# A change to a kernel

A Trainium2 kernel in raw Bass for eight cores. Each change is traced through the code before it is run; then its result is given, and at the end why.

## The inputs

The reference program's inputs, by name, type and shape, before any split over the cores:

~~~text
dense_ctx: float32 [512, 16]
ids: int32 [512, 39]
tbl_0: float32 [125000, 16]
tbl_1: float32 [1000, 16]
tbl_2: float32 [125000, 16]
tbl_3: float32 [125000, 16]
tbl_4: float32 [125000, 16]
tbl_5: float32 [125000, 16]
tbl_6: float32 [1250, 16]
tbl_7: float32 [1250, 16]
tbl_8: float32 [12500, 16]
tbl_9: float32 [1250, 16]
tbl_10: float32 [1000, 16]
tbl_11: float32 [12500, 16]
tbl_12: float32 [125000, 16]
tbl_13: float32 [125000, 16]
tbl_14: float32 [1000, 16]
tbl_15: float32 [1250, 16]
tbl_16: float32 [12500, 16]
tbl_17: float32 [1000, 16]
tbl_18: float32 [125000, 16]
tbl_19: float32 [12500, 16]
tbl_20: float32 [125000, 16]
tbl_21: float32 [125000, 16]
tbl_22: float32 [125000, 16]
tbl_23: float32 [125000, 16]
tbl_24: float32 [1000, 16]
tbl_25: float32 [125000, 16]
tbl_26: float32 [1000, 16]
tbl_27: float32 [12500, 16]
tbl_28: float32 [125000, 16]
tbl_29: float32 [12500, 16]
tbl_30: float32 [1250, 16]
tbl_31: float32 [1250, 16]
tbl_32: float32 [1000, 16]
tbl_33: float32 [1250, 16]
tbl_34: float32 [1250, 16]
tbl_35: float32 [12500, 16]
tbl_36: float32 [1250, 16]
tbl_37: float32 [12500, 16]
tbl_38: float32 [1250, 16]
W_top1: float32 [400, 512]
b_top1: float32 [512]
W_top2: float32 [512, 256]
b_top2: float32 [256]
W_top3: float32 [256, 1]
L0_rec_W0: float32 [128, 1521]
L0_rec_b0: float32 [128]
L0_rec_W1: float32 [128, 4992]
L0_rec_b1: float32 [128]
L0_rec_W2: float32 [128, 4992]
L0_rec_b2: float32 [128]
~~~

## The kernel

This version passes the check below. Parts that the changes do not touch are left out, as marked.

~~~python
from contextlib import ExitStack
import numpy as np
import concourse.bass as bass
from concourse import mybir
ALU = mybir.AluOpType
ACT = mybir.ActivationFunctionType
AX_X = mybir.AxisListType.X
F32 = mybir.dt.float32
F32R = mybir.dt.float32r
I32 = mybir.dt.int32
CORES = 8
P = 128
BANK = 512
BATCH, F, D = 512, 39, 16
H = 128
B = BATCH // CORES
TILE_B = P // D
TILES = B // TILE_B
SINGLES = 2
GATHERS = 3
GATHER_F = F // GATHERS
ROWS = TILE_B * GATHER_F
GROUP = P // F
GROUP_ROWS = GROUP * F
GROUPS = (TILES - SINGLES) // GROUP
GROUP_AT = SINGLES * GATHERS
NGATHER = GROUP_AT + GROUPS * TILE_B
UNITS = SINGLES + GROUPS
def unit_of(t):
    return t if t < SINGLES else SINGLES + (t - SINGLES) // GROUP
def tiles_of(u):
    first = u if u < SINGLES else SINGLES + (u - SINGLES) * GROUP
    return first, first + (1 if u < SINGLES else GROUP)
def gathers_of(u):
    first = u * GATHERS if u < SINGLES else GROUP_AT + (u - SINGLES) * TILE_B
    return first, first + (GATHERS if u < SINGLES else TILE_B)
NDELTA = (F + 1) // 2
PAIRS = NDELTA * F
CHUNK_DELTAS = P // F
PAIR_ROWS = CHUNK_DELTAS * F
PAIR_CHUNKS = -(-NDELTA // CHUNK_DELTAS)
PAD_PAIRS = PAIR_CHUNKS * PAIR_ROWS
QUAD_PARTS = [[(0, 2), (2, 4), (4, PAIR_CHUNKS)], [(0, 4), (4, PAIR_CHUNKS)]]
WRAPPED = F + NDELTA - 1
WRAPPED_ROWS = F + PAIR_CHUNKS * CHUNK_DELTAS - 1
JC = BANK // H
CHUNKS = -(-F // JC)
FIELDS = [list(range(c * JC, min(F, c * JC + JC))) for c in range(CHUNKS)]
VBANKS = 5
LAST_G2_BANK = (TILES * CHUNKS - VBANKS) % VBANKS
ACT_CHUNKS = [[1, 3, 5, 7, 9]] * (TILES - 1) + [[0, 2, 4, 6]]
DVE_CHUNKS = [[c for c in range(CHUNKS) if c not in a] for a in ACT_CHUNKS]
NPROD = max(len(a) for a in ACT_CHUNKS)
G2_FIRST = 12
G2_FIELDS = [(0, G2_FIRST), (G2_FIRST, F + 1)]
FE = F + 1
K_TOP = 3
N1, N2 = 512, 256
M1, M2 = N1 // P, N2 // P
WIDE = 96
COL_B0, COL_B2, COL_BT1 = 0, 1, 2
COL_BT2 = COL_BT1 + M1
COL_WT3 = COL_BT2 + M2
NCOLS = COL_WT3 + M2
CONST_IDENT, CONST_TILE = 0, P
CONST_BSEL = CONST_TILE + TILE_B
CONST_JSEL = CONST_BSEL + TILE_B
CONST_FOLD = CONST_JSEL + GATHER_F
NCONST = CONST_FOLD + WIDE
X0_AT = PAIR_CHUNKS * P
SIDE_X1, SIDE_G2 = 0, P
TURN_AT = 0
FORM_AT = {0: 4, 3: 1}
FIRST_AT = {(0, 9): 2, (1, 6): 3, (2, 4): 4, (3, 4): 5, (4, 4): 6, (5, 4): 7}
Z1_AT = 5
PRODUCTS_AT = [0, 8] + [6] * (TILES - 2)
G2_AT = 9
LAYER0_FROM = [2, 4] + [2] * (TILES - 2)
LAYER0_PARTS = [range(0, 3), range(3, 5), range(5, 7)]
SPREAD_IN = {2: 2, 4: 3}
W2_FROM = 1
W1_AHEAD = [2] * 4 + [4] * (CHUNKS - 4)
B1_AT = 4
WARM = [16, 4, 1, 0]
GATHER_STEPS = [0, 3, 6, TILE_B]
def w2_chunks(t):
    c = 2 * (t - W2_FROM)
    return (c, c + 1) if 0 <= c < CHUNKS else ()
def parts_done(t, n):
    return sum(len(QUAD_PARTS[u]) for u in range(t)) + n
def x0_done(u):
    return 2 * min(u, SINGLES) + max(u - SINGLES, 0) + 1
def dve_chunk(t, c):
    return c in DVE_CHUNKS[t]
def sums_done(t, c):
    before = sum(len(FIELDS[x]) for u in range(t) for x in DVE_CHUNKS[u])
    return before + sum(len(FIELDS[x]) for x in DVE_CHUNKS[t] if x <= c)
def muls_done(t, k):
    before = sum(len(FIELDS[x]) for u in range(t) for x in ACT_CHUNKS[u])
    return before + sum(len(FIELDS[x]) for x in ACT_CHUNKS[t][:k + 1])
def partials_done(t, i):
    return sum(len(ACT_CHUNKS[u]) + 1 for u in range(t)) + i
def build_program():
    return bass.Bass("TRN2", target_bir_lowering=False)
def bass_dlrm(nc, table, index, consts, cols, w0, b1, w1, w2, dense, wt1_h, wt1_d, wt2_h, y):
    ctx = ExitStack()
    with ctx:
        def sb(name, shape, dt=F32):
            return ctx.enter_context(nc.sbuf_tensor(name, shape, dt))
        def sem(name):
            return ctx.enter_context(nc.semaphore(name))
        index_raw = sb("index_raw", [GROUP_ROWS, 2, NGATHER], I32)
        row_of = sb("row_of", [GROUP_ROWS, NGATHER], I32)
        const_sb = sb("const_sb", [P, NCONST])
        col_sb = sb("col_sb", [P, NCOLS])
        ident = const_sb[:, CONST_IDENT:CONST_IDENT + P]
        tile_mask = const_sb[:, CONST_TILE:CONST_TILE + TILE_B]
        sample_mask = const_sb[0:ROWS, CONST_BSEL:CONST_BSEL + TILE_B]
        parts_fold = const_sb[:, CONST_FOLD:CONST_FOLD + WIDE]
        field_select = const_sb[0:ROWS, CONST_JSEL:CONST_JSEL + GATHER_F]
        b1_row = sb("b1_row", [P, H])
        emb = sb("emb", [GROUP_ROWS, NGATHER, D])
# ... lines 123 to 128 left out
        x0_rows = nc.dram_tensor("x0_rows", (TILES - SINGLES, WRAPPED_ROWS, P), F32, kind="Internal").ap()
# ... lines 130 to 132 left out
        w_raw = sb("w_raw", [P, F * H])
        w1_hi = sb("w1_hi", [P, F * H], F32R)
        w1_lo = sb("w1_lo", [P, F * H], F32R)
        w2_parts = sb("w2_parts", [P, 2, F * H], F32R)
        x1_hi = sb("x1_hi", [P, TILES, P], F32R)
        x1_lo = sb("x1_lo", [P, TILES, P], F32R)
        acc = sb("acc", [P, 2, 2 * H])
        prod = sb("prod", [P, NPROD, JC * H])
        partial = sb("partial", [P, 2, JC * H])
        x2 = sb("x2", [P, 2, H])
        g2_parts = sb("g2_parts", [P, FE, 2, B], F32R)
        z2 = sb("z2", [P, WIDE])
        b0_x16 = sb("b0_x16", [P, 1])
        b2_x16 = sb("b2_x16", [P, 1])
        z1_raw = sb("z1_raw", [P, B])
        z1 = sb("z1", [P, WIDE])
        z3_parts = sb("z3_parts", [2 * B, 2 * H])
        z3 = sb("z3", [P, WIDE])
        dense_sb = sb("dense_sb", [D, WIDE])
        wt1 = sb("wt1", [P, K_TOP, N1])
# ... lines 153 to 157 left out
        v = ctx.enter_context(nc.psum_tensor("v", [P, VBANKS, BANK], F32))
        quad_ps = ctx.enter_context(nc.psum_tensor("quad_ps", [P, 2 * BANK], F32))
        side = ctx.enter_context(nc.psum_tensor("side", [P, BANK], F32))
        x0_ps = [v[:, VBANKS - 1, 0:F] if u == 1 else quad_ps[:, X0_AT:X0_AT + GROUP_ROWS] for u in range(UNITS)]
        def quad_part_ps(t, a, b):
            if t == 0 and a < QUAD_PARTS[0][0][1]:
                return v[0:PAIR_ROWS, 1, a * P:b * P]
            return quad_ps[0:PAIR_ROWS, a * P:b * P]
        idle_ps = v[:, 0, 0:P]
        pair_first = quad_ps[0:PAIR_ROWS, BANK:BANK + P]
        x1_ps = [side[:, SIDE_X1:SIDE_X1 + P] if t < SINGLES else quad_ps[:, 0:P] for t in range(TILES)]
        g2_ps = [side[:, SIDE_G2:SIDE_G2 + TILE_B * FE]] * (TILES - 1) + [v[:, LAST_G2_BANK, 0:TILE_B * FE]]
        h1_ps = [quad_ps[:, (c // 2) * BANK + (c % 2) * WIDE:][:, 0:WIDE] for c in range(M1)]
        z3_parts_ps, z3_ps = v[:, (LAST_G2_BANK + 1) % VBANKS, 0:2 * H], side[:, 0:WIDE]
        h2_ps = [v[:, (LAST_G2_BANK + 2 + c) % VBANKS, 0:WIDE] for c in range(M2)]
        y_ps = v[0:1, (LAST_G2_BANK + 2 + M2) % VBANKS, 0:WIDE]
        s_index, s_const, s_cols, s_b1, s_w0 = (sem(n) for n in ("s_index", "s_const", "s_cols", "s_b1", "s_w0"))
        s_w1 = [sem(f"s_w1_{c}") for c in range(CHUNKS)]
        s_w2 = [sem(f"s_w2_{c}") for c in range(0, CHUNKS, 2)]
        s_top, s_out = sem("s_top"), sem("s_out")
        s_field = [[sem(f"s_field{u}_{n}") for n in range(GATHERS)] for u in range(SINGLES)]
        s_gathered = [sem(f"s_gathered{u}") for u in range(SINGLES, UNITS)]
# ... lines 180 to 183 left out
        s_zeros = sem("s_zeros")
        s_w0_sum = sem("s_w0_sum")
        s_w1_hi, s_w1_lo = sem("s_w1_hi"), sem("s_w1_lo")
        s_w2_hi = sem("s_w2_hi")
        s_w2_lo_pool, s_w2_lo_dve = sem("s_w2_lo_pool"), sem("s_w2_lo_dve")
        s_scaled = sem("s_scaled")
        s_emb_spread = sem("s_emb_spread")
        s_x0_ps = sem("s_x0_ps")
# ... lines 192 to 197 left out
        s_quad_rows = sem("s_quad_rows")
# ... lines 199 to 206 left out
        s_partial = sem("s_partial")
        s_x2 = sem("s_x2")
        s_g2_ps = sem("s_g2_ps")
        s_g2_hi, s_g2_lo = sem("s_g2_hi"), sem("s_g2_lo")
        s_g2_last_hi = sem("s_g2_last_hi")
        s_z2 = sem("s_z2")
        s_z1_full = sem("s_z1_full")
        s_z3_parts_ps, s_z3_parts = sem("s_z3_parts_ps"), sem("s_z3_parts")
        s_z3_ps, s_z3 = sem("s_z3_ps"), sem("s_z3")
        s_h1_ps, s_h2_ps, s_y_ps = sem("s_h1_ps"), sem("s_h2_ps"), sem("s_y_ps")
        s_h1_act, s_h1_dve, s_h2_act, s_h2_dve = (sem(n) for n in ("s_h1_act", "s_h1_dve", "s_h2_act", "s_h2_dve"))
        s_y = sem("s_y")
        def chunk_cols(c):
            return slice(FIELDS[c][0] * H, (FIELDS[c][-1] + 1) * H)
        block = ctx.enter_context(nc.Block())
        @block.sync
        def _(sp):
            sp.dma_start(index_raw[:, :, :], index).then_inc(s_index, 16)
            sp.dma_start(const_sb[:, :], consts).then_inc(s_const, 16)
            sp.dma_start(w0_raw[:, :, :], w0).then_inc(s_w0, 16)
            sp.dma_start(col_sb[:, :], cols).then_inc(s_cols, 16)
            for c in range(CHUNKS):
                if c >= W1_AHEAD[c]:
                    sp.wait_ge(s_w1[c - W1_AHEAD[c]], 16)
                if c == B1_AT:
                    sp.dma_start(b1_row[:, :], b1.broadcast_to([P, H])).then_inc(s_b1, 16)
                sp.dma_start(w_raw[:, chunk_cols(c)], w1[:, chunk_cols(c)]).then_inc(s_w1[c], 16)
            def lay_w2(c):
                a, b = FIELDS[c][0] * H, (FIELDS[c + 1][-1] + 1) * H
                sp.wait_ge(s_w1_lo, c + 2)
                sp.dma_start(w_raw[:, a:b], w2[:, a:b]).then_inc(s_w2[c // 2], 16)
            def lay_rows(t):
                u = unit_of(t)
                row = (t - tiles_of(u)[0]) * F
                g, h = gathers_of(u)
                sp.wait_ge(s_gathered[u - SINGLES], 16 * TILE_B)
                for at, n in ((0, F), (F, WRAPPED_ROWS - F)):
                    sp.dma_start(x0_rows[t - SINGLES, at:at + n, :].rearrange("j (g d) -> j g d", d=D),
                                 emb[row:row + n, g:h, :]).then_inc(s_x0_rows[t - SINGLES], 16)
            def lay_pairs(t):
                rows = x0_rows[t - SINGLES, :, :]
                sp.wait_ge(s_x0_rows[t - SINGLES], 32)
                if t - 2 >= SINGLES:
                    sp.wait_ge(s_quad_rows, t - 1 - SINGLES)
                else:
                    sp.wait_ge(s_w0_sum, 1)
                for e in range(CHUNK_DELTAS):
                    second = bass.AP(tensor=rows.tensor, offset=rows.offset + e * P,
                                     ap=[[P, F], [CHUNK_DELTAS * P, PAIR_CHUNKS], [1, P]])
                    sp.dma_start(pair_second[e * F:(e + 1) * F, t % 2, :].rearrange("j (c p) -> j c p", p=P),
                                 second).then_inc(s_pairs[t - SINGLES], 16)
# ... lines 258 to 276 left out
        def _(pool):
            def gather(u, first=0, end=None):
                a, b = gathers_of(u)
                rows = ROWS if u < SINGLES else GROUP_ROWS
                for g in range(a + first, b if end is None else a + end):
                    nc.gpsimd.indirect_dma_start(
                        emb[0:rows, g, :], None, table,
                        bass.IndirectOffsetOnAxis(row_of[0:rows, g:g + 1], 0)).then_inc(
                            s_field[u][g - a] if u < SINGLES else s_gathered[u - SINGLES], 16)
            def spread_x0(t):
                pool.wait_ge(s_x0, x0_done(t))
                pool.wait_ge(s_ready, 1)
                nc.gpsimd.tensor_tensor(
                    spread[:, t, :, 0:F], tile_mask.unsqueeze(2).broadcast_to([P, TILE_B, F]),
                    x0[:, t, 0:F].unsqueeze(1).broadcast_to([P, TILE_B, F]), ALU.mult).then_inc(s_spread, 1)
            def sum_products(t):
                into, last = partial[:, t % 2, :], len(ACT_CHUNKS[t]) - 1
                for k in range(1, last + 1):
                    w = len(FIELDS[ACT_CHUNKS[t][k]]) * H
                    if k > 1:
                        pool.wait_ge(s_partial, partials_done(t, k - 1))
                    elif t >= 2:
                        pool.wait_ge(s_x2, t - 1)
                    pool.wait_ge(s_mul, muls_done(t, k))
                    nc.gpsimd.tensor_tensor(into[:, 0:w], prod[:, 0, 0:w] if k == 1 else into[:, 0:w],
                                            prod[:, k, 0:w], ALU.add).then_inc(s_partial, 1)
                pool.wait_ge(s_partial, partials_done(t, last))
                nc.gpsimd.tensor_tensor(into[:, 0:2 * H], into[:, 0:2 * H], into[:, 2 * H:4 * H],
                                        ALU.add).then_inc(s_partial, 1)
            def finish_x2(t):
                into = partial[:, t % 2, :]
                pool.wait_ge(s_partial, partials_done(t, len(ACT_CHUNKS[t])))
                if t < TILES - 1:
                    pool.wait_ge(s_sum, sums_done(t, CHUNKS))
                    nc.gpsimd.tensor_tensor(into[:, 0:2 * H], into[:, 0:2 * H], acc[:, t % 2, :],
                                            ALU.add).then_inc(s_partial, 1)
                    pool.wait_ge(s_partial, partials_done(t + 1, 0))
                if t >= 2:
                    pool.wait_ge(s_g2_ps, t - 1)
                nc.gpsimd.tensor_tensor(x2[:, t % 2, :], into[:, 0:H], into[:, H:2 * H], ALU.add).then_inc(s_x2, 1)
            def w2_low(c):
                pool.wait_ge(s_w2_hi, c + 1)
                nc.gpsimd.tensor_tensor(w2_parts[:, 1, chunk_cols(c)], w_raw[:, chunk_cols(c)],
                                        w2_parts[:, 0, chunk_cols(c)].bitcast(F32), ALU.subtract).then_inc(s_w2_lo_pool, 1)
            for one in (z1, z2, z3, dense_sb):
                nc.gpsimd.memset(one[:, B:WIDE], 0.0)
            for several in (h1, h2):
                ins = nc.gpsimd.memset(several[:, :, B:WIDE], 0.0)
            ins.then_inc(s_zeros, 1)
            pool.wait_ge(s_index, 16)
            nc.gpsimd.tensor_tensor(row_of[:, :], index_raw[:, 0, :], index_raw[:, 1, :], ALU.add).then_inc(s_row_of, 1)
            pool.wait_ge(s_row_of, 1)
            for u in range(UNITS - 1):
                gather(u)
            pool.wait_ge(s_const, 16)
            for t in range(TILES):
                if t < SINGLES:
                    spread_x0(t)
                if t < len(GATHER_STEPS) - 1:
                    gather(UNITS - 1, GATHER_STEPS[t], GATHER_STEPS[t + 1])
                if t > 0 and w2_chunks(t - 1):
                    w2_low(w2_chunks(t - 1)[0])
                sum_products(t)
                finish_x2(t)
        @block.scalar
        def _(act):
            def w1_high(c):
                act.wait_ge(s_w1[c], 16)
                nc.scalar.activation(w1_hi[:, chunk_cols(c)], w_raw[:, chunk_cols(c)], ACT.Copy).then_inc(s_w1_hi, 1)
            def copy_x0(u):
                a, b = tiles_of(u)
                formed = x0_ps[u][:, 0:(b - a) * F].rearrange("p (t j) -> p t j", j=F)
                act.wait_ge(s_x0_ps, u + 1)
                nc.scalar.activation(x0[:, a:b, 0:F], formed, ACT.Copy).then_inc(s_x0, 1)
                if u < SINGLES:
                    nc.scalar.activation(x0[:, a:b, F:WRAPPED], formed[:, :, 0:WRAPPED - F], ACT.Copy).then_inc(s_x0, 1)
            def spread_part(u, n):
                a, b = tiles_of(u)
                if n == 0:
                    act.wait_ge(s_ready, 1)
                    act.wait_ge(s_x0, x0_done(u))
                nc.scalar.activation(spread[:, a:b, n, 0:F], x0[:, a:b, 0:F], ACT.Copy,
                                     scale=tile_mask[:, n:n + 1]).then_inc(s_spread_group, 1)
            def copy_quad(t):
                for part, (a, b) in enumerate(QUAD_PARTS[t]):
                    act.wait_ge(s_quad_ps, parts_done(t, part + 1))
                    nc.scalar.activation(quad[:, t % 2, a * P:b * P], quad_part_ps(t, a, b), ACT.Copy).then_inc(s_quad, 1)
            def x1_high(t):
                if t == 0:
                    act.wait_ge(s_cols, 16)
                act.wait_ge(s_x1_ps, t + 1)
                nc.scalar.activation(x1_hi[:, t, :], x1_ps[t], ACT.Identity,
                                     bias=col_sb[:, COL_B0:COL_B0 + 1]).then_inc(s_x1_hi, 1)
            def products(t, c):
                k = ACT_CHUNKS[t].index(c)
                act.wait_ge(s_v, t * CHUNKS + c + 1)
                if t > 0:
                    act.wait_ge(s_partial, partials_done(t - 1, max(k, 1)))
                for x, j in enumerate(FIELDS[c]):
                    nc.scalar.activation(prod[:, k, x * H:(x + 1) * H],
                                         v[:, (t * CHUNKS + c) % VBANKS, x * H:(x + 1) * H],
                                         ACT.Copy, scale=x0[:, t, j:j + 1]).then_inc(s_mul, 1)
            def g2_high(t):
                act.wait_ge(s_g2_ps, t + 1)
                nc.scalar.activation(g2_parts[:, :, 0, t * TILE_B:(t + 1) * TILE_B],
                                     g2_ps[t].rearrange("p (b j) -> p j b", b=TILE_B), ACT.Copy).then_inc(s_g2_hi, 1)
            def w2_high(c):
                act.wait_ge(s_w2[c // 2], 16)
                nc.scalar.activation(w2_parts[:, 0, chunk_cols(c)], w_raw[:, chunk_cols(c)], ACT.Copy).then_inc(s_w2_hi, 1)
            act.wait_ge(s_const, 16)
            nc.scalar.activation(choose[:, :, :, :], ident[0:GROUP_ROWS, 0:GROUP_ROWS].rearrange(
                "r (t j) -> r t j", j=F).unsqueeze(2).broadcast_to([GROUP_ROWS, GROUP, CHUNK_DELTAS, F]),
                ACT.Copy).then_inc(s_choose, 1)
            for c in range(2):
                w1_high(c)
# ... lines 392 to 400 left out
            nc.scalar.mul(b0_x16[:, :], col_sb[:, COL_B0:COL_B0 + 1], float(D)).then_inc(s_scaled, 1)
            nc.scalar.mul(b2_x16[:, :], col_sb[:, COL_B2:COL_B2 + 1], float(D)).then_inc(s_scaled, 1)
            for t in range(TILES):
                for c in range(CHUNKS):
# ... lines 405 to 411 left out
                        x1_high(t + 1)
                    if not dve_chunk(t, c):
                        products(t, c)
                    if c == 8:
                        for e in w2_chunks(t):
                            w2_high(e)
                    if (t, c) == (TILES - 1, Z1_AT):
                        act.wait_ge(s_z1, TILES)
                        act.wait_ge(s_scaled, 2)
                        nc.scalar.activation(z1[:, 0:B], z1_raw[:, :], ACT.Identity,
                                             bias=b0_x16[:, 0:1]).then_inc(s_z1_full, 1)
                if t > 0:
                    g2_high(t - 1)
            act.wait_ge(s_z3_parts_ps, 1)
            nc.scalar.activation(z3_parts[:, :], z3_parts_ps, ACT.Copy).then_inc(s_z3_parts, 1)
            act.wait_ge(s_z3_ps, 1)
            nc.scalar.activation(z3[:, 0:B], z3_ps[:, 0:B], ACT.Identity, bias=b2_x16[:, 0:1]).then_inc(s_z3, 1)
            act.wait_ge(s_h1_ps, 1)
            for c in range(M1 // 2):
                nc.scalar.activation(h1[:, c, 0:B], h1_ps[c][:, 0:B], ACT.Relu,
                                     bias=col_sb[:, COL_BT1 + c:COL_BT1 + c + 1]).then_inc(s_h1_act, 1)
            act.wait_ge(s_h2_ps, 1)
            nc.scalar.activation(h2[:, 0, 0:B], h2_ps[0][:, 0:B], ACT.Relu, bias=col_sb[:, COL_BT2:COL_BT2 + 1]).then_inc(s_h2_act, 1)
            act.wait_ge(s_y_ps, 1)
            nc.scalar.activation(y_row[:, :], y_ps[:, 0:B], ACT.Copy).then_inc(s_y, 1)
        @block.vector
        def _(dve):
            def w1_low(c):
                dve.wait_ge(s_w1_hi, c + 1)
                nc.vector.tensor_tensor(w1_lo[:, chunk_cols(c)], w_raw[:, chunk_cols(c)], w1_hi[:, chunk_cols(c)].bitcast(F32),
                                        ALU.subtract).then_inc(s_w1_lo, 1)
            def spread_emb(t):
                if t == 0:
                    dve.wait_ge(s_const, 16)
                for n in range(GATHERS):
                    dve.wait_ge(s_field[t][n], 16)
                    nc.vector.tensor_tensor(
                        emb_spread[:, t, n, :, :],
                        emb[0:ROWS, t * GATHERS + n, :].unsqueeze(1).broadcast_to([ROWS, TILE_B, D]),
                        sample_mask.unsqueeze(2).broadcast_to([ROWS, TILE_B, D]), ALU.mult).then_inc(s_emb_spread, 1)
            def pair_products(t):
                dve.wait_ge(s_x0, x0_done(t) + 1)
                one = x0[:, t, 0:F]
                for part in QUAD_PARTS[t]:
                    a, b = part[0] * CHUNK_DELTAS, min(part[1] * CHUNK_DELTAS, NDELTA)
                    shifted = bass.AP(tensor=one.tensor, offset=one.offset + a, ap=[one.ap[0], [1, b - a], [1, F]])
                    nc.vector.tensor_tensor(
                        quad_t[:, t % 2, a * F:b * F].rearrange("p (e j) -> p e j", j=F),
                        one.unsqueeze(1).broadcast_to([P, b - a, F]), shifted, ALU.mult).then_inc(s_quad_t, 1)
            def row_products(t):
                dve.wait_ge(s_pairs[t - SINGLES], 16 * CHUNK_DELTAS)
                dve.wait_ge(s_first, t - SINGLES + 1)
                dve.wait_ge(s_x1_ps, t - 1)
                nc.vector.tensor_tensor(
                    quad[:, t % 2, :].rearrange("q (c p) -> q c p", p=P),
                    pair_second[:, t % 2, :].rearrange("q (c p) -> q c p", p=P),
                    pair_first.unsqueeze(1).broadcast_to([PAIR_ROWS, PAIR_CHUNKS, P]),
                    ALU.mult).then_inc(s_quad_rows, 1)
            def x1_low(t):
                dve.wait_ge(s_x1_hi, t + 1)
                nc.vector.scalar_tensor_tensor(out=x1_lo[:, t, :], in0=x1_ps[t], scalar=col_sb[:, COL_B0:COL_B0 + 1],
                                               in1=x1_hi[:, t, :].bitcast(F32), op0=ALU.add,
                                               op1=ALU.subtract).then_inc(s_x1_lo, 1)
                nc.vector.tensor_reduce(z1_raw[:, t * TILE_B:(t + 1) * TILE_B],
                                        x1_ps[t].rearrange("p (b d) -> p b d", d=D), AX_X, ALU.add).then_inc(s_z1, 1)
            def g2_low(t):
                dve.wait_ge(s_g2_hi, t + 1)
                high = g2_parts[:, :, 0, t * TILE_B:(t + 1) * TILE_B]
                nc.vector.tensor_tensor(g2_parts[:, :, 1, t * TILE_B:(t + 1) * TILE_B],
                                        g2_ps[t].rearrange("p (b j) -> p j b", b=TILE_B), high.bitcast(F32),
                                        ALU.subtract).then_inc(s_g2_lo, 1)
            def w2_low(c):
                dve.wait_ge(s_w2_hi, c + 1)
                nc.vector.tensor_tensor(w2_parts[:, 1, chunk_cols(c)], w_raw[:, chunk_cols(c)],
                                        w2_parts[:, 0, chunk_cols(c)].bitcast(F32), ALU.subtract).then_inc(s_w2_lo_dve, 1)
            def sums(t, c):
                done = sums_done(t, c) - len(FIELDS[c])
                k = done - sums_done(t, -1)
                dve.wait_ge(s_v, t * CHUNKS + c + 1)
                if t == 0 and k == 0:
                    dve.wait_ge(s_b1, 16)
                if k == 0 and t >= 2:
                    dve.wait_ge(s_x2, t - 1)
                for x, j in enumerate(FIELDS[c]):
                    into = acc[:, t % 2, (k % 2) * H:(k % 2) * H + H]
                    term = v[:, (t * CHUNKS + c) % VBANKS, x * H:(x + 1) * H]
                    weight = x0[:, t, j:j + 1]
                    if k >= 2:
                        dve.wait_ge(s_sum, done - 1)
                    if k == 1:
                        nc.vector.tensor_scalar(into, term, weight, None, ALU.mult).then_inc(s_sum, 1)
                    else:
                        nc.vector.scalar_tensor_tensor(out=into, in0=term, scalar=weight,
                                                       in1=b1_row[:, :] if k == 0 else into,
                                                       op0=ALU.mult, op1=ALU.add).then_inc(s_sum, 1)
                    k += 1
                    done += 1
# ... lines 509 to 525 left out
            for t in range(TILES):
                for c in range(CHUNKS):
                    if dve_chunk(t, c):
                        sums(t, c)
                    if (t, c) == (1, 0):
                        row_products(2)
                    if c == 1 and t > 1:
                        g2_low(t - 2)
                        if w2_chunks(t - 1):
                            w2_low(w2_chunks(t - 1)[1])
                    if c == LAYER0_FROM[t] + len(LAYER0_PARTS) and t + 1 < TILES:
                        x1_low(t + 1)
                    if c == PRODUCTS_AT[t] and SINGLES < t + 2 < TILES:
                        row_products(t + 2)
            t = TILES - 1
            g2_low(TILES - 2)
            dve.wait_ge(s_g2_ps, TILES)
            for n, (a, b) in enumerate(G2_FIELDS):
                whole = g2_ps[t].rearrange("p (b j) -> p j b", b=TILE_B)[:, a:b, :]
                high, low = (g2_parts[:, a:b, e, t * TILE_B:(t + 1) * TILE_B] for e in range(2))
                nc.vector.tensor_copy(high, whole).then_inc(s_g2_last_hi, 1)
                dve.wait_ge(s_g2_last_hi, n + 1)
                nc.vector.tensor_tensor(low, whole, high.bitcast(F32), ALU.subtract).then_inc(s_g2_lo, 1)
            dve.wait_ge(s_g2_hi, TILES - 1)
            dve.wait_ge(s_g2_lo, TILES + 1)
            nc.vector.tensor_tensor(z2[:, 0:B], g2_parts[:, F, 0, :].bitcast(F32), g2_parts[:, F, 1, :].bitcast(F32),
                                    ALU.add).then_inc(s_z2, 1)
            dve.wait_ge(s_h1_ps, 2)
            for c in range(M1 // 2, M1):
                nc.vector.tensor_scalar(h1[:, c, 0:B], h1_ps[c][:, 0:B], col_sb[:, COL_BT1 + c:COL_BT1 + c + 1], 0.0,
                                        ALU.add, ALU.max).then_inc(s_h1_dve, 1)
            dve.wait_ge(s_h2_ps, 2)
            nc.vector.tensor_scalar(h2[:, 1, 0:B], h2_ps[1][:, 0:B], col_sb[:, COL_BT2 + 1:COL_BT2 + 2], 0.0,
                                    ALU.add, ALU.max).then_inc(s_h2_dve, 1)
        @block.tensor
        def _(pe):
            def form_x0(u):
                a, b = tiles_of(u)
                if u >= SINGLES:
                    pe.wait_ge(s_quad, parts_done(SINGLES, 0))
                    pe.wait_ge(s_x0, x0_done(u) - 1)
                    if u > SINGLES:
                        pe.wait_ge(s_quad_rows, tiles_of(u)[0] - SINGLES)
                if u < SINGLES:
                    for n in range(GATHERS):
                        pe.wait_ge(s_emb_spread, u * GATHERS + n + 1)
                        ins = nc.tensor.matmul(x0_ps[u][:, n * GATHER_F:(n + 1) * GATHER_F],
                                               emb_spread[:, u, n, :, :].rearrange("r b d -> r (b d)"), field_select,
                                               start=True, stop=True)
                else:
                    g, h = gathers_of(u)
                    pe.wait_ge(s_gathered[u - SINGLES], 16 * TILE_B)
                    ins = nc.tensor.transpose(x0_ps[u], emb[:, g:h, :].rearrange("r g d -> r (g d)"),
                                              ident[0:GROUP_ROWS, 0:GROUP_ROWS])
                ins.then_inc(s_x0_ps, 1)
            def form_first(t):
                u = unit_of(t)
                pe.wait_ge(s_choose, 1)
                pe.wait_ge(s_x0, x0_done(u))
                if t > SINGLES:
                    pe.wait_ge(s_quad_rows, t - SINGLES)
                g, h = gathers_of(u)
                at = t - tiles_of(u)[0]
                nc.tensor.matmul(pair_first, choose[:, at, :, :].rearrange("r e j -> r (e j)"),
                                 emb[:, g:h, :].rearrange("r g d -> r (g d)"), start=True, stop=True).then_inc(s_first, 1)
            def turn_pairs(t):
                if t > 0:
                    pe.wait_ge(s_quad, parts_done(t, 0))
                    pe.wait_ge(s_x0, x0_done(t) + 1)
                for part, (a, b) in enumerate(QUAD_PARTS[t]):
                    pe.wait_ge(s_quad_t, parts_done(t, part + 1))
                    for c in range(a, b):
                        ins = nc.tensor.transpose(quad_part_ps(t, c, c + 1),
                                                  quad_t[:, t % 2, c * PAIR_ROWS:(c + 1) * PAIR_ROWS], ident)
                    ins.then_inc(s_quad_ps, 1)
# ... lines 601 to 617 left out
            def layer1(t, c):
# ... lines 619 to 634 left out
                if c == 0:
                    pe.wait_ge(s_x1_lo, t + 1)
                nc.tensor.matmul(out, x1_lo[:, t, :], w1_hi[:, chunk_cols(c)], start=False, stop=True).then_inc(s_v, 1)
            def form_g2(t, terms=()):
                if t < SINGLES:
                    pe.wait_ge(s_spread, t + 1)
                else:
                    pe.wait_ge(s_spread_group, TILE_B * (unit_of(t) - SINGLES + 1))
                if t == 0:
                    pe.wait_ge(s_z1, SINGLES)
                elif t < TILES - 1:
                    pe.wait_ge(s_g2_lo, t)
                over = spread[:, t, :, :].rearrange("p b j -> p (b j)")
                pe.wait_ge(s_x2, t + 1)
                for n, (term, added) in enumerate([(x2[:, t % 2, :], None), *terms]):
                    if added is not None:
                        pe.wait_ge(s_sum, added)
                    ins = nc.tensor.matmul(g2_ps[t], term, over, start=(n == 0), stop=(n == len(terms)))
                ins.then_inc(s_g2_ps, 1)
            def keep_warm(n):
                for _ in range(n):
                    nc.tensor.matmul(idle_ps, ident, ident, start=True, stop=True)
            pe.wait_ge(s_const, 16)
# ... lines 658 to 665 left out
            for t in range(TILES):
                for c in range(CHUNKS):
# ... lines 668 to 673 left out
                        form_x0(unit_of(t + 2))
                    if (t, c) in FIRST_AT:
                        form_first(FIRST_AT[t, c])
                    if c == G2_AT and t > 0:
                        form_g2(t - 1)
            def add_z2(chunks):
                for c in chunks:
                    nc.tensor.matmul(h1_ps[c], wt1[:, 1, c * P:(c + 1) * P], z2[:, :], start=False, stop=False,
                                     skip_group_check=True)
            pe.wait_ge(s_zeros, 1)
            pe.wait_ge(s_z1_full, 1)
            pe.wait_ge(s_top, 64)
            for c in range(M1):
                nc.tensor.matmul(h1_ps[c], wt1[:, 0, c * P:(c + 1) * P], z1[:, :], start=(c % 2 == 0), stop=False,
                                 skip_group_check=True)
            t, added = TILES - 1, sums_done(TILES - 1, CHUNKS)
            halves = [(added - sums_done(t, -1)) % 2, (added - sums_done(t, -1) + 1) % 2]
            pe.wait_ge(s_sum, sums_done(t, VBANKS + LAST_G2_BANK))
            form_g2(t, terms=[(acc[:, t % 2, h * H:(h + 1) * H], added - 1 + n) for n, h in enumerate(halves)])
            for c in range(M1):
                nc.tensor.matmul(h1_ps[c], wt1_dense[:, c * P:(c + 1) * P], dense_sb[:, :], start=False, stop=False,
                                 skip_group_check=True)
            pe.wait_ge(s_mul, muls_done(TILES - 1, CHUNKS))
            pe.wait_ge(s_w2_lo_pool, CHUNKS // 2)
            pe.wait_ge(s_w2_lo_dve, CHUNKS // 2)
            for j in range(F):
                if j in (0, G2_FIRST):
                    pe.wait_ge(s_g2_lo, TILES + (j > 0))
                ins = nc.tensor.matmul(z3_parts_ps, g2_parts[:, j, :, :].rearrange("k e b -> k (e b)"),
                                       w2_parts[:, :, j * H:(j + 1) * H], start=(j == 0), stop=(j == F - 1))
            ins.then_inc(s_z3_parts_ps, 1)
            pe.wait_ge(s_z2, 1)
            add_z2(range(M1 // 2))
            pe.wait_ge(s_z3_parts, 1)
            for part in range(2):
                ins = nc.tensor.matmul(z3_ps, z3_parts[:, part * H:(part + 1) * H], parts_fold, start=(part == 0),
                                       stop=(part == 1))
            ins.then_inc(s_z3_ps, 1)
            add_z2(range(M1 // 2, M1))
            pe.wait_ge(s_z3, 1)
            for c in range(M1):
                ins = nc.tensor.matmul(h1_ps[c], wt1[:, 2, c * P:(c + 1) * P], z3[:, :], start=False, stop=True,
                                       skip_group_check=True)
                if c % 2 == 1:
                    ins.then_inc(s_h1_ps, 1)
            for c in range(M2):
                for k in range(M1):
# ... lines 721 to 724 left out
                    ins = nc.tensor.matmul(h2_ps[c], wt2[:, k, c * P:(c + 1) * P], h1[:, k, :], start=(k == 0),
                                           stop=(k == M1 - 1))
                ins.then_inc(s_h2_ps, 1)
            for k in range(M2):
                pe.wait_ge(s_h2_dve if k else s_h2_act, 1)
                ins = nc.tensor.matmul(y_ps, col_sb[:, COL_WT3 + k:COL_WT3 + k + 1], h2[:, k, :], start=(k == 0),
                                       stop=(k == M2 - 1))
            ins.then_inc(s_y_ps, 1)
def constants():
    out = np.zeros((P, NCONST), np.float32)
    out[:, CONST_IDENT:CONST_IDENT + P] = np.eye(P, dtype=np.float32)
    for p in range(P):
        out[p, CONST_TILE + p // D] = 1.0
        out[p, CONST_FOLD + p % B] = 1.0
    for r in range(ROWS):
        out[r, CONST_BSEL + r // GATHER_F] = 1.0
        out[r, CONST_JSEL + r % GATHER_F] = 1.0
    return out
def gather_layout(fields):
    out = np.zeros((GROUP_ROWS, NGATHER), fields.dtype)
    singles = fields[:SINGLES * TILE_B].reshape(SINGLES, TILE_B, GATHERS, GATHER_F)
    out[:ROWS, :GROUP_AT] = singles.transpose(1, 3, 0, 2).reshape(ROWS, GROUP_AT)
    groups = fields[SINGLES * TILE_B:].reshape(GROUPS, GROUP, TILE_B, F)
    out[:, GROUP_AT:] = groups.transpose(1, 3, 0, 2).reshape(GROUP_ROWS, GROUPS * TILE_B)
    return out
def pair_layout(w):
    rows = np.zeros((PAD_PAIRS, H), np.float32)
    for q in range(PAIRS):
        delta, j = divmod(q, F)
        rows[q] = w[:, j, (j + delta) % F]
    return rows.reshape(PAIR_CHUNKS, PAIR_ROWS, H).transpose(1, 0, 2).reshape(PAIR_ROWS, PAIR_CHUNKS * H)
def columns(a):
    return np.asarray(a).reshape(-1, P).T
def kernel(**inputs):
# ... lines 759 to 761 left out
    def given(name, each):
        each = [np.ascontiguousarray(a) for a in each]
        for c in range(CORES):
            maps[c][f"in_{name}_dram"] = each[c % len(each)]
        return nc.dram_tensor(f"in_{name}_dram", each[0].shape, mybir.dt.from_np(each[0].dtype), kind="ExternalInput").ap()
# ... lines 767 to 778 left out
    w2 = np.asarray(inputs["L0_rec_W2"]).reshape(H, F, H).transpose(2, 1, 0).reshape(H, F * H)
# ... lines 780 to 783 left out
    y = nc.dram_tensor("out_y_dram", (1, B), F32, kind="ExternalOutput").ap()
# ... lines 785 to 793 left out
~~~

## The check

Each version is built for the chip and then run in the instruction-level simulator with its race detector on. The run must end, and the outputs must be finite and agree with the reference within bounds. A version can fail by a data race, a semaphore race, a deadlock, NaN or inf, wrong values, a read of memory that it has not written, or a refusal by the build. The simulator fills memory that was never written with NaN and refuses most reads of bytes that still belong to an earlier tile.

## Change 1, to the kernel above

~~~diff
--- before.py
+++ after.py
@@ -58,6 +58,10 @@
 N1, N2 = 512, 256
 M1, M2 = N1 // P, N2 // P
 WIDE = 96
+QUARTER = 32
+QUARTERS = P // QUARTER
+HALF_B = QUARTER
+HALF_T = HALF_B // TILE_B
 COL_B0, COL_B2, COL_BT1 = 0, 1, 2
 COL_BT2 = COL_BT1 + M1
 COL_WT3 = COL_BT2 + M2
@@ -66,7 +70,7 @@
 CONST_BSEL = CONST_TILE + TILE_B
 CONST_JSEL = CONST_BSEL + TILE_B
 CONST_FOLD = CONST_JSEL + GATHER_F
-NCONST = CONST_FOLD + WIDE
+NCONST = CONST_FOLD + HALF_B
 X0_AT = PAIR_CHUNKS * P
 SIDE_X1, SIDE_G2 = 0, P
 TURN_AT = 0
@@ -78,14 +82,12 @@
 LAYER0_FROM = [2, 4] + [2] * (TILES - 2)
 LAYER0_PARTS = [range(0, 3), range(3, 5), range(5, 7)]
 SPREAD_IN = {2: 2, 4: 3}
-W2_FROM = 1
+Z3_TILE = 6
+Z3_STEPS = [0, 4, 8, 12, 16, 20, 24, 28, 32, 36, F]
 W1_AHEAD = [2] * 4 + [4] * (CHUNKS - 4)
 B1_AT = 4
 WARM = [16, 4, 1, 0]
 GATHER_STEPS = [0, 3, 6, TILE_B]
-def w2_chunks(t):
-    c = 2 * (t - W2_FROM)
-    return (c, c + 1) if 0 <= c < CHUNKS else ()
 def parts_done(t, n):
     return sum(len(QUAD_PARTS[u]) for u in range(t)) + n
 def x0_done(u):
@@ -116,7 +118,7 @@
         ident = const_sb[:, CONST_IDENT:CONST_IDENT + P]
         tile_mask = const_sb[:, CONST_TILE:CONST_TILE + TILE_B]
         sample_mask = const_sb[0:ROWS, CONST_BSEL:CONST_BSEL + TILE_B]
-        parts_fold = const_sb[:, CONST_FOLD:CONST_FOLD + WIDE]
+        parts_fold = const_sb[:, CONST_FOLD:CONST_FOLD + HALF_B]
         field_select = const_sb[0:ROWS, CONST_JSEL:CONST_JSEL + GATHER_F]
         b1_row = sb("b1_row", [P, H])
         emb = sb("emb", [GROUP_ROWS, NGATHER, D])
@@ -133,20 +135,21 @@
         w_raw = sb("w_raw", [P, F * H])
         w1_hi = sb("w1_hi", [P, F * H], F32R)
         w1_lo = sb("w1_lo", [P, F * H], F32R)
-        w2_parts = sb("w2_parts", [P, 2, F * H], F32R)
+        w2_sb = sb("w2_sb", [P, F * H])
         x1_hi = sb("x1_hi", [P, TILES, P], F32R)
         x1_lo = sb("x1_lo", [P, TILES, P], F32R)
         acc = sb("acc", [P, 2, 2 * H])
         prod = sb("prod", [P, NPROD, JC * H])
         partial = sb("partial", [P, 2, JC * H])
         x2 = sb("x2", [P, 2, H])
-        g2_parts = sb("g2_parts", [P, FE, 2, B], F32R)
-        z2 = sb("z2", [P, WIDE])
+        g2_flat = sb("g2_flat", [P, F * B + WIDE])
+        g2_sb = g2_flat[:, 0:FE * B].rearrange("p (j b) -> p j b", b=B)
+        z2 = g2_flat[:, F * B:F * B + WIDE]
         b0_x16 = sb("b0_x16", [P, 1])
         b2_x16 = sb("b2_x16", [P, 1])
         z1_raw = sb("z1_raw", [P, B])
         z1 = sb("z1", [P, WIDE])
-        z3_parts = sb("z3_parts", [2 * B, 2 * H])
+        z3_parts = sb("z3_parts", [P, 2, H])
         z3 = sb("z3", [P, WIDE])
         dense_sb = sb("dense_sb", [D, WIDE])
         wt1 = sb("wt1", [P, K_TOP, N1])
@@ -168,12 +171,13 @@
         x1_ps = [side[:, SIDE_X1:SIDE_X1 + P] if t < SINGLES else quad_ps[:, 0:P] for t in range(TILES)]
         g2_ps = [side[:, SIDE_G2:SIDE_G2 + TILE_B * FE]] * (TILES - 1) + [v[:, LAST_G2_BANK, 0:TILE_B * FE]]
         h1_ps = [quad_ps[:, (c // 2) * BANK + (c % 2) * WIDE:][:, 0:WIDE] for c in range(M1)]
-        z3_parts_ps, z3_ps = v[:, (LAST_G2_BANK + 1) % VBANKS, 0:2 * H], side[:, 0:WIDE]
+        z3_parts_ps = [quad_ps[:, BANK:BANK + H], v[:, (LAST_G2_BANK + 1) % VBANKS, 0:H]]
+        z3_ps = [quad_ps[:, BANK + H:BANK + H + HALF_B], side[:, 0:HALF_B]]
         h2_ps = [v[:, (LAST_G2_BANK + 2 + c) % VBANKS, 0:WIDE] for c in range(M2)]
         y_ps = v[0:1, (LAST_G2_BANK + 2 + M2) % VBANKS, 0:WIDE]
         s_index, s_const, s_cols, s_b1, s_w0 = (sem(n) for n in ("s_index", "s_const", "s_cols", "s_b1", "s_w0"))
         s_w1 = [sem(f"s_w1_{c}") for c in range(CHUNKS)]
-        s_w2 = [sem(f"s_w2_{c}") for c in range(0, CHUNKS, 2)]
+        s_w2 = sem("s_w2")
         s_top, s_out = sem("s_top"), sem("s_out")
         s_field = [[sem(f"s_field{u}_{n}") for n in range(GATHERS)] for u in range(SINGLES)]
         s_gathered = [sem(f"s_gathered{u}") for u in range(SINGLES, UNITS)]
@@ -184,8 +188,6 @@
         s_zeros = sem("s_zeros")
         s_w0_sum = sem("s_w0_sum")
         s_w1_hi, s_w1_lo = sem("s_w1_hi"), sem("s_w1_lo")
-        s_w2_hi = sem("s_w2_hi")
-        s_w2_lo_pool, s_w2_lo_dve = sem("s_w2_lo_pool"), sem("s_w2_lo_dve")
         s_scaled = sem("s_scaled")
         s_emb_spread = sem("s_emb_spread")
         s_x0_ps = sem("s_x0_ps")
@@ -207,9 +209,8 @@
         s_partial = sem("s_partial")
         s_x2 = sem("s_x2")
         s_g2_ps = sem("s_g2_ps")
-        s_g2_hi, s_g2_lo = sem("s_g2_hi"), sem("s_g2_lo")
-        s_g2_last_hi = sem("s_g2_last_hi")
-        s_z2 = sem("s_z2")
+        s_g2 = sem("s_g2")
+        s_g2_last = sem("s_g2_last")
         s_z1_full = sem("s_z1_full")
         s_z3_parts_ps, s_z3_parts = sem("s_z3_parts_ps"), sem("s_z3_parts")
         s_z3_ps, s_z3 = sem("s_z3_ps"), sem("s_z3")
@@ -233,8 +234,7 @@
                 sp.dma_start(w_raw[:, chunk_cols(c)], w1[:, chunk_cols(c)]).then_inc(s_w1[c], 16)
             def lay_w2(c):
                 a, b = FIELDS[c][0] * H, (FIELDS[c + 1][-1] + 1) * H
-                sp.wait_ge(s_w1_lo, c + 2)
-                sp.dma_start(w_raw[:, a:b], w2[:, a:b]).then_inc(s_w2[c // 2], 16)
+                sp.dma_start(w2_sb[:, a:b], w2[:, a:b]).then_inc(s_w2, 16)
             def lay_rows(t):
                 u = unit_of(t)
                 row = (t - tiles_of(u)[0]) * F
@@ -314,10 +314,6 @@
                 if t >= 2:
                     pool.wait_ge(s_g2_ps, t - 1)
                 nc.gpsimd.tensor_tensor(x2[:, t % 2, :], into[:, 0:H], into[:, H:2 * H], ALU.add).then_inc(s_x2, 1)
-            def w2_low(c):
-                pool.wait_ge(s_w2_hi, c + 1)
-                nc.gpsimd.tensor_tensor(w2_parts[:, 1, chunk_cols(c)], w_raw[:, chunk_cols(c)],
-                                        w2_parts[:, 0, chunk_cols(c)].bitcast(F32), ALU.subtract).then_inc(s_w2_lo_pool, 1)
             for one in (z1, z2, z3, dense_sb):
                 nc.gpsimd.memset(one[:, B:WIDE], 0.0)
             for several in (h1, h2):
@@ -334,8 +330,6 @@
                     spread_x0(t)
                 if t < len(GATHER_STEPS) - 1:
                     gather(UNITS - 1, GATHER_STEPS[t], GATHER_STEPS[t + 1])
-                if t > 0 and w2_chunks(t - 1):
-                    w2_low(w2_chunks(t - 1)[0])
                 sum_products(t)
                 finish_x2(t)
         @block.scalar
@@ -376,13 +370,17 @@
                     nc.scalar.activation(prod[:, k, x * H:(x + 1) * H],
                                          v[:, (t * CHUNKS + c) % VBANKS, x * H:(x + 1) * H],
                                          ACT.Copy, scale=x0[:, t, j:j + 1]).then_inc(s_mul, 1)
-            def g2_high(t):
+            def g2_out(t):
                 act.wait_ge(s_g2_ps, t + 1)
-                nc.scalar.activation(g2_parts[:, :, 0, t * TILE_B:(t + 1) * TILE_B],
-                                     g2_ps[t].rearrange("p (b j) -> p j b", b=TILE_B), ACT.Copy).then_inc(s_g2_hi, 1)
-            def w2_high(c):
-                act.wait_ge(s_w2[c // 2], 16)
-                nc.scalar.activation(w2_parts[:, 0, chunk_cols(c)], w_raw[:, chunk_cols(c)], ACT.Copy).then_inc(s_w2_hi, 1)
+                nc.scalar.activation(g2_sb[:, :, t * TILE_B:(t + 1) * TILE_B],
+                                     g2_ps[t].rearrange("p (b j) -> p j b", b=TILE_B), ACT.Copy).then_inc(s_g2, 1)
+            def z3_out(half):
+                act.wait_ge(s_z3_parts_ps, half + 1)
+                nc.scalar.activation(z3_parts[:, half, :], z3_parts_ps[half], ACT.Copy).then_inc(s_z3_parts, 1)
+            def z3_full(half):
+                act.wait_ge(s_z3_ps, half + 1)
+                nc.scalar.activation(z3[:, half * HALF_B:(half + 1) * HALF_B], z3_ps[half], ACT.Identity,
+                                     bias=b2_x16[:, 0:1]).then_inc(s_z3, 1)
             act.wait_ge(s_const, 16)
             nc.scalar.activation(choose[:, :, :, :], ident[0:GROUP_ROWS, 0:GROUP_ROWS].rearrange(
                 "r (t j) -> r t j", j=F).unsqueeze(2).broadcast_to([GROUP_ROWS, GROUP, CHUNK_DELTAS, F]),
@@ -412,20 +410,19 @@
                         x1_high(t + 1)
                     if not dve_chunk(t, c):
                         products(t, c)
-                    if c == 8:
-                        for e in w2_chunks(t):
-                            w2_high(e)
+                    if (t, c) == (Z3_TILE + 1, 1):
+                        z3_out(0)
+                    if (t, c) == (Z3_TILE + 1, 7):
+                        z3_full(0)
                     if (t, c) == (TILES - 1, Z1_AT):
                         act.wait_ge(s_z1, TILES)
                         act.wait_ge(s_scaled, 2)
                         nc.scalar.activation(z1[:, 0:B], z1_raw[:, :], ACT.Identity,
                                              bias=b0_x16[:, 0:1]).then_inc(s_z1_full, 1)
                 if t > 0:
-                    g2_high(t - 1)
-            act.wait_ge(s_z3_parts_ps, 1)
-            nc.scalar.activation(z3_parts[:, :], z3_parts_ps, ACT.Copy).then_inc(s_z3_parts, 1)
-            act.wait_ge(s_z3_ps, 1)
-            nc.scalar.activation(z3[:, 0:B], z3_ps[:, 0:B], ACT.Identity, bias=b2_x16[:, 0:1]).then_inc(s_z3, 1)
+                    g2_out(t - 1)
+            z3_out(1)
+            z3_full(1)
             act.wait_ge(s_h1_ps, 1)
             for c in range(M1 // 2):
                 nc.scalar.activation(h1[:, c, 0:B], h1_ps[c][:, 0:B], ACT.Relu,
@@ -474,16 +471,6 @@
                                                op1=ALU.subtract).then_inc(s_x1_lo, 1)
                 nc.vector.tensor_reduce(z1_raw[:, t * TILE_B:(t + 1) * TILE_B],
                                         x1_ps[t].rearrange("p (b d) -> p b d", d=D), AX_X, ALU.add).then_inc(s_z1, 1)
-            def g2_low(t):
-                dve.wait_ge(s_g2_hi, t + 1)
-                high = g2_parts[:, :, 0, t * TILE_B:(t + 1) * TILE_B]
-                nc.vector.tensor_tensor(g2_parts[:, :, 1, t * TILE_B:(t + 1) * TILE_B],
-                                        g2_ps[t].rearrange("p (b j) -> p j b", b=TILE_B), high.bitcast(F32),
-                                        ALU.subtract).then_inc(s_g2_lo, 1)
-            def w2_low(c):
-                dve.wait_ge(s_w2_hi, c + 1)
-                nc.vector.tensor_tensor(w2_parts[:, 1, chunk_cols(c)], w_raw[:, chunk_cols(c)],
-                                        w2_parts[:, 0, chunk_cols(c)].bitcast(F32), ALU.subtract).then_inc(s_w2_lo_dve, 1)
             def sums(t, c):
                 done = sums_done(t, c) - len(FIELDS[c])
                 k = done - sums_done(t, -1)
@@ -529,27 +516,15 @@
                         sums(t, c)
                     if (t, c) == (1, 0):
                         row_products(2)
-                    if c == 1 and t > 1:
-                        g2_low(t - 2)
-                        if w2_chunks(t - 1):
-                            w2_low(w2_chunks(t - 1)[1])
                     if c == LAYER0_FROM[t] + len(LAYER0_PARTS) and t + 1 < TILES:
                         x1_low(t + 1)
                     if c == PRODUCTS_AT[t] and SINGLES < t + 2 < TILES:
                         row_products(t + 2)
             t = TILES - 1
-            g2_low(TILES - 2)
             dve.wait_ge(s_g2_ps, TILES)
             for n, (a, b) in enumerate(G2_FIELDS):
-                whole = g2_ps[t].rearrange("p (b j) -> p j b", b=TILE_B)[:, a:b, :]
-                high, low = (g2_parts[:, a:b, e, t * TILE_B:(t + 1) * TILE_B] for e in range(2))
-                nc.vector.tensor_copy(high, whole).then_inc(s_g2_last_hi, 1)
-                dve.wait_ge(s_g2_last_hi, n + 1)
-                nc.vector.tensor_tensor(low, whole, high.bitcast(F32), ALU.subtract).then_inc(s_g2_lo, 1)
-            dve.wait_ge(s_g2_hi, TILES - 1)
-            dve.wait_ge(s_g2_lo, TILES + 1)
-            nc.vector.tensor_tensor(z2[:, 0:B], g2_parts[:, F, 0, :].bitcast(F32), g2_parts[:, F, 1, :].bitcast(F32),
-                                    ALU.add).then_inc(s_z2, 1)
+                nc.vector.tensor_copy(g2_sb[:, a:b, t * TILE_B:(t + 1) * TILE_B],
+                                      g2_ps[t].rearrange("p (b j) -> p j b", b=TILE_B)[:, a:b, :]).then_inc(s_g2_last, 1)
             dve.wait_ge(s_h1_ps, 2)
             for c in range(M1 // 2, M1):
                 nc.vector.tensor_scalar(h1[:, c, 0:B], h1_ps[c][:, 0:B], col_sb[:, COL_BT1 + c:COL_BT1 + c + 1], 0.0,
@@ -643,7 +618,7 @@
                 if t == 0:
                     pe.wait_ge(s_z1, SINGLES)
                 elif t < TILES - 1:
-                    pe.wait_ge(s_g2_lo, t)
+                    pe.wait_ge(s_g2, t)
                 over = spread[:, t, :, :].rearrange("p b j -> p (b j)")
                 pe.wait_ge(s_x2, t + 1)
                 for n, (term, added) in enumerate([(x2[:, t % 2, :], None), *terms]):
@@ -651,6 +626,17 @@
                         pe.wait_ge(s_sum, added)
                     ins = nc.tensor.matmul(g2_ps[t], term, over, start=(n == 0), stop=(n == len(terms)))
                 ins.then_inc(s_g2_ps, 1)
+            def z3_terms(half, fields):
+                for j in fields:
+                    q = j % QUARTERS
+                    ins = nc.tensor.matmul(z3_parts_ps[half][q * QUARTER:(q + 1) * QUARTER, :],
+                                           g2_sb[:, j, half * HALF_B:(half + 1) * HALF_B], w2_sb[:, j * H:(j + 1) * H],
+                                           start=(j < QUARTERS), stop=(j >= F - QUARTERS))
+                if fields[-1] == F - 1:
+                    ins.then_inc(s_z3_parts_ps, 1)
+            def fold_z3(half):
+                pe.wait_ge(s_z3_parts, half + 1)
+                nc.tensor.matmul(z3_ps[half], z3_parts[:, half, :], parts_fold, start=True, stop=True).then_inc(s_z3_ps, 1)
             def keep_warm(n):
                 for _ in range(n):
                     nc.tensor.matmul(idle_ps, ident, ident, start=True, stop=True)
@@ -674,6 +660,14 @@
                         form_x0(unit_of(t + 2))
                     if (t, c) in FIRST_AT:
                         form_first(FIRST_AT[t, c])
+                    if t == Z3_TILE:
+                        if c == 0:
+                            pe.wait_ge(s_w2, 16 * (CHUNKS // 2))
+                            pe.wait_ge(s_g2, HALF_T)
+                            pe.wait_ge(s_quad_rows, TILES - SINGLES)
+                        z3_terms(0, range(Z3_STEPS[c], Z3_STEPS[c + 1]))
+                    if (t, c) == (Z3_TILE + 1, 5):
+                        fold_z3(0)
                     if c == G2_AT and t > 0:
                         form_g2(t - 1)
             def add_z2(chunks):
@@ -694,23 +688,14 @@
                 nc.tensor.matmul(h1_ps[c], wt1_dense[:, c * P:(c + 1) * P], dense_sb[:, :], start=False, stop=False,
                                  skip_group_check=True)
             pe.wait_ge(s_mul, muls_done(TILES - 1, CHUNKS))
-            pe.wait_ge(s_w2_lo_pool, CHUNKS // 2)
-            pe.wait_ge(s_w2_lo_dve, CHUNKS // 2)
-            for j in range(F):
-                if j in (0, G2_FIRST):
-                    pe.wait_ge(s_g2_lo, TILES + (j > 0))
-                ins = nc.tensor.matmul(z3_parts_ps, g2_parts[:, j, :, :].rearrange("k e b -> k (e b)"),
-                                       w2_parts[:, :, j * H:(j + 1) * H], start=(j == 0), stop=(j == F - 1))
-            ins.then_inc(s_z3_parts_ps, 1)
-            pe.wait_ge(s_z2, 1)
+            pe.wait_ge(s_g2, TILES - 1)
+            for n, (a, b) in enumerate(G2_FIELDS):
+                pe.wait_ge(s_g2_last, n + 1)
+                z3_terms(1, range(a, min(b, F)))
             add_z2(range(M1 // 2))
-            pe.wait_ge(s_z3_parts, 1)
-            for part in range(2):
-                ins = nc.tensor.matmul(z3_ps, z3_parts[:, part * H:(part + 1) * H], parts_fold, start=(part == 0),
-                                       stop=(part == 1))
-            ins.then_inc(s_z3_ps, 1)
+            fold_z3(1)
             add_z2(range(M1 // 2, M1))
-            pe.wait_ge(s_z3, 1)
+            pe.wait_ge(s_z3, 2)
             for c in range(M1):
                 ins = nc.tensor.matmul(h1_ps[c], wt1[:, 2, c * P:(c + 1) * P], z3[:, :], start=False, stop=True,
                                        skip_group_check=True)
@@ -735,7 +720,7 @@
     out[:, CONST_IDENT:CONST_IDENT + P] = np.eye(P, dtype=np.float32)
     for p in range(P):
         out[p, CONST_TILE + p // D] = 1.0
-        out[p, CONST_FOLD + p % B] = 1.0
+        out[p, CONST_FOLD + p % HALF_B] = 1.0
     for r in range(ROWS):
         out[r, CONST_BSEL + r // GATHER_F] = 1.0
         out[r, CONST_JSEL + r % GATHER_F] = 1.0
~~~

### Trace

1. The diff, hunk by hunk.
- Constants: `QUARTER` 32, `QUARTERS` 4, `HALF_B` 32, `HALF_T` 4; the fold constant narrows to 32 columns; `Z3_TILE = 6`, `Z3_STEPS` added; `w2_chunks` removed.
- SBUF: `w2_parts` becomes fp32 `w2_sb`; `g2_parts` becomes `g2_flat` with views `g2_sb` and `z2`; `z3_parts` becomes [P, 2, H].
- PSUM: `z3_parts_ps` and `z3_ps` become two-entry lists, entry 0 in `quad_ps` bank 1.
- Semaphores: one `s_w2`; `s_g2` and `s_g2_last` replace the hi/lo set and `s_z2`.
- SP: `lay_w2` loads `w2_sb` without a wait. Pool: `w2_low` removed.
- ACT: `g2_out`, `z3_out`, `z3_full`; half 0 at (7,1) and (7,7), half 1 at the end.
- DVE: low parts removed; the last tile is copied plainly.
- PE: `form_g2` waits on `s_g2`; `z3_terms`, `fold_z3`; half 0 in tile 6 and at (7,5); new tail.
- Host: fold matrix modulo 32.

2. Sizes. B=64, TILE_B=8, TILES=8, F=39, NDELTA=20, PAIR_CHUNKS=7, X0_AT=896, CHUNKS=10. `w2_parts` took 39,936 bytes per partition and `w2_sb` takes 19,968; `g2_parts` took 20,480 and `g2_flat` takes (2496+96)*4 = 10,368. Space shrinks.

3. Does `z2` have a writer for every column? It starts at 39*64, which is `g2_sb[:, F, 0]`, so columns 0..63 are field 39 of `g2_sb`. Seven `g2_out` calls write samples 0..55, and the two DVE copies (0..12, 12..40) write 56..63. Pool's memset writes 64..95, which `s_zeros` covers. Before `add_z2` PE waits for `s_g2` 7 and `s_g2_last` 1 and 2. Closed.

4. Is `z3_terms` legal and right? Each stationary operand is [128, 32] and each moving operand [128, 128], both fp32. Outputs start at partitions 0, 32, 64 and 96. j=0..3 start the four quarters; j=35..38 stop quarters 3, 0, 1, 2. The Trainium skill says a first matmul clears bits only over the bank and the 32-partition quadrants it writes, so four interleaved groups do not clear each other. Steps run 0..4, middle 16..20, last 36..39, where `fields[-1]` is 38 and the increment comes once. The tail's ranges 0..12 and 12..39 increment once too.

5. Does the fold match? Partition 32q+b holds quarter q of sample b; the constant is 1 at column p % 32. The product `z3_parts[:, half, :]` transposed times [128, 32] sums four quarters into [H, 32]. Values agree.

6. Inputs of half 0. At (6,0) PE waits for `s_w2` 80, the full total of five 16-increments, so the shared semaphore is not tested part-way. The callers of `lay_w2` are left out. `s_g2` 4 means tiles 0..3, samples 0..31; ACT issues `g2_out(3)` at the end of tile 4. There is no cycle there.

7. Is bank 1 of `quad_ps` free in tile 6? `pair_first` lies at 512..639 and group x0 at 896..1012. The wait `s_quad_rows` 6 follows `row_products(7)`, issued by DVE at (5,6), the last reader of `pair_first`. The last group copy is covered by `form_first`'s wait on `s_x0`. Tile 6's x1 is in bank 0. Free.

8. The half 0 hand-off. PE finishes terms at (6,9), ACT copies at (7,1), PE folds at (7,5) after `s_z3_parts` 1, and ACT reads `z3_ps[0]` at (7,7) after `s_z3_ps` 1. Each wait has an earlier producer, so these cannot deadlock. `b2_x16` is guarded by ACT's `s_scaled` 2 wait at (7,5).

9. When are columns 640..671 of `quad_ps` next written? `h1_ps[3]` is BANK+96 with width 96: 608..703. `h1_ps[2]` is 512..607, in the same bank. Their first matmuls, on `z1`, are issued after PE's loop behind only `s_zeros` 1, `s_z1_full` 1 and `s_top` 64. Is `z3_full(0)` finished then?

10. ACT order in tile 7: `z3_out(0)` at c=1, the `z1` activation incrementing `s_z1_full` at c=5, `products(7,6)` at c=6, `z3_full(0)` at c=7. So `s_z1_full` is raised before the read is issued and proves nothing about it. `z3_full(0)` raises `s_z3` to 1; PE's printed wait on `s_z3` is 2, far later.

11. Could another PE wait imply it? ACT's increments after `z3_full(0)` are `s_g2` 7 (`g2_out(6)`), then half 1's and the top layers'. `s_mul` reaches its final value at (7,6), before `z3_full(0)`, as tile 7's ACT chunks are 0, 2, 4, 6. PE's `s_g2` 7 and `s_mul` waits both come after the `z1` matmuls. Inside the loop, `form_g2(6)` at (7,9) waits for `s_g2` 6, `s_spread_group` and `s_x2` 7, all from work ahead of ACT's (7,7); Pool's `finish_x2(6)` uses tile 6 sums. `layer1` is partly left out, but its lines are unchanged, and any wait there on the old `s_z3`, first raised in the tail, would have hung the earlier version. No path is found.

12. Does the old version share this? There `z3_ps` lay in `side`, not in h1's bank; the overlap is new. The Trainium skill says TensorE writing and ScalarE reading one bank and quadrant at once is a collision, even at disjoint columns; here columns 640..671 also coincide.

13. Half 1. LAST_G2_BANK = 75 % 5 = 0, so its parts use v bank 1, last used by chunk (7,6), read by ACT; the `s_mul` wait covers that. `z3_ps[1]` in `side` follows `s_g2` 7, after all seven side readers. `form_g2(t)` waits `s_g2` t, so the side region is read before its rewrite. Clean.

14. Weighing. Layout, values, has_written groups and waits for half 0 and half 1 hold. One fault stands: the `z1` matmuls into `h1_ps[2]` and `h1_ps[3]` have no order against ACT's read of `z3_ps[0]`. In time the read probably comes first, as PE still has layer1 chunks to run, so values may be right; a detector of unordered accesses should still report it. The forecast is a data race in bank 1 of `quad_ps`.

Verdict before the run: it fails with a data race (chance of passing: 10 in 100).

### Result

The version failed with a data race.

~~~text
PsumBankConflict: PSUM bank conflict (core 0): PE WRITE(quad_ps) and the earlier Activation READ(quad_ps) both use PSUM bank 6, partitions 0-31, and nothing orders them: the earlier instruction is Activation instruction #206 and engine PE is only synchronized with Activation instructions through #201.
Prior Instruction I-665 : ACT Activation out=[dt.float32@z3_set:[[96, 128], [1, 32]]] in=[dt.float32@quad_ps_set+640:[[1024, 128], [1, 32]], dt.float32@b2_x16_set:[[1, 128], [1, 1]], 1, 0] func=ActivationFunctionType.Identity  update:S[s_z3]++1
Current Instruction I-1769 :  PE Matmult out=[dt.float32@quad_ps_set+512:[[1024, 128], [1, 96]]] in=[dt.float32@z1_set:[[96, 128], [1, 96]], dt.float32@wt1_set+256:[[1536, 128], [1, 128]]] start_tensor_calc=True stop_tensor_calc=False tile_size=(128, 128) tile_position=(0, 0) 
~~~

## Trying a fix

Steps 9 to 11 found this. Activation #206, reading `quad_ps` +640, is `z3_full(0)`; the PE matmul at +512 is the `z1` matmul into `h1_ps[2]`. Four products separate #206 from #201, the `z1` activation behind `s_z1_full`. PE must wait for `s_z3` 1 first.

~~~diff
--- before.py
+++ after.py
@@ -677,4 +677,5 @@
             pe.wait_ge(s_zeros, 1)
             pe.wait_ge(s_z1_full, 1)
+            pe.wait_ge(s_z3, 1)
             pe.wait_ge(s_top, 64)
             for c in range(M1):
~~~

`z3_full(0)` is the first instruction to raise `s_z3`, so the count of 1 orders its read before all four `z1` matmuls. It needs only `fold_z3(0)`, which PE issues at (7,5), so no cycle arises. The second increment depends on PE work after the new wait, so the count stays clear. The remaining risk is a fault in the half 1 tail or in left-out lines, which the run had not reached; its printed waits look complete. Chance of passing: 90 in 100.

The patched version passed the check.

The pass confirms that waiting for `s_z3` 1 cures the reported conflict, and that the half 1 tail, not reached before, holds in the simulator; it was not run on a chip. The forecast's "It needs only `fold_z3(0)`" is too narrow: `z3_full(0)` also follows `products(7, 6)` in ACT's queue. The patch also holds the matmuls into `h1_ps[0]` and `h1_ps[1]`, which write the other bank and did not need the wait; by the code a wait inside the loop before the matmul of `c == 2` would serve, but that was not run.

## Why change 1 failed

The deciding rule, in the message and on the Trainium skill's PSUM page, is that two engines in one bank and quadrant need an order, even on disjoint columns. Before the change `z3_ps` lay in `side`, outside the bank of `h1_ps[2]` and `h1_ps[3]`. On a chip an overlap in time raises a collision error and spoils the read; whether it would overlap is not run.

The trace in hindsight. The forecast before the first run was right, and steps 9 to 11 decided it. Step 13's "all seven side readers" is false, as it counts only the g2 reads of `side`; the x1 reads of tiles 0 and 1 in that bank are ordered earlier, by the wait of `form_g2(0)` on `s_z1`. Step 12 adds that columns coincide; that holds for `h1_ps[3]`, while the reported pair meets only in the bank. Step 11 rested in part on unprinted `layer1` lines; the message settles that doubt. Step 14's remark that the read probably comes first is a guess about timing; on a chip it was not run.

To carry over. When a change moves a result into a PSUM bank that a later stage reuses, check that the later stage's first matmul in each bank and quadrant is ordered after the other engines' last accesses there. A wait, direct or through other engines, on a count raised by such an access or by later work that is itself ordered after it gives that order; a count that the reading engine raises before its read does not.
